# A change to a kernel

A Trainium2 kernel in raw Bass. Each change is traced through the code before it is run; then its result is given, and at the end why.

## The inputs

The reference program's inputs, by name, type and shape:

~~~text
x: float32 [1, 64, 128]
ctx_1024: float32 [1, 6272, 128]
L0_xattn_in_proj_weight: float32 [384, 128]
L0_xattn_in_proj_bias: float32 [384]
L0_xattn_out_proj_weight: float32 [128, 128]
L0_xattn_out_proj_bias: float32 [128]
L0_xattn_lambda_q1: float32 [4]
L0_xattn_lambda_k1: float32 [4]
L0_xattn_lambda_q2: float32 [4]
L0_xattn_lambda_k2: float32 [4]
L0_attn_w_q: float32 [128, 128]
L0_attn_w_k: float32 [128, 128]
L0_attn_w_v: float32 [128, 128]
L0_attn_w_o: float32 [128, 128]
L0_attn_rel_bias_table: float32 [32, 16]
L0_ffn_rw1: float32 [128, 512]
L0_ffn_rb1: float32 [512]
L0_ffn_rw2: float32 [512, 8]
L0_ffn_rb2: float32 [8]
L0_ffn_ew1: float32 [8, 128, 512]
L0_ffn_eb1: float32 [8, 512]
L0_ffn_ew2: float32 [8, 512, 128]
L0_ffn_eb2: float32 [8, 128]
~~~

## The kernel

This version passes the check below. Parts that the changes do not touch are left out, as marked.

~~~python
from contextlib import ExitStack
import numpy as np
import concourse.bass as bass
from concourse import mybir
F32 = mybir.dt.float32
F16 = mybir.dt.float16
U32 = mybir.dt.uint32
ALU = mybir.AluOpType
ACT = mybir.ActivationFunctionType
AX = mybir.AxisListType
P = 128
T = 64
S = 6272
D = 128
H = 16
HD = D // H
SUB = HD // 2
GROUPS = H // 2
GD = 2 * HD
BLK = 32
STK = 4 * GD
VW = HD + 1
KT = S // P
CHUNKS = 7
CK = S // CHUNKS
U = 2 * CHUNKS
UK = S // U
SCALE_IN = 16.0
MSCALE = SCALE_IN * SCALE_IN
MPAIR = float(np.array([MSCALE, MSCALE], np.float16).view(np.float32)[0])
EPS = 1e-5
LAMBDA_INIT = 0.8 - 0.6
E = 8
FH = 512
FC = FH // P
WSCALE = 16.0
N1 = FH + E * FH
N2 = E * FC * D
STAGE = 1024
N_BIAS = 6 * P
HALFROWS = 64
KROWS = 4 * HD
ROW0 = 32
MAX_ROW = (0, 96)
PAIRS = 13
NT = 4
COLS = 2 * T
RING = 3
PROBS = 8
KBUF = 3
CAUGHT_UP = 2
BIAS_AT = 4
SUMS_AT_ROW = (1, 2, 3, 4, 5, 6)
SUMS_AT = (11,)
UNITS_AT = ((1, 1, 1, 1, 1, 1, 2, 1, 1, 2, 1, 1), (1,) * 12, (0,) * 12)
VALUES_AT = ((0, 0, 0, 0, 2, 2, 1, 1, 1, 1, 1, 0), (2, 0, 1, 1, 1, 1, 1, 1, 1, 1, 1, 0), (2, 0, 1, 1, 1, 1, 1, 1, 1, 1, 1, 0))
SPLIT1 = 4 * CK
SECOND_AT = 5
PER_SLOT = 2 * PAIRS + 1
LAST_E = PER_SLOT * GROUPS - 1
RING_BANK = []
for e in range(LAST_E + 1):
    RING_BANK.append(min((4, 5, 6) if e <= PER_SLOT * (GROUPS - 1) else (4, 5, 6, 2, 3),
                         key=lambda b: max([n for n in range(e) if RING_BANK[n] == b], default=b - 8)))
ORDER = [(x.rstrip("0123456789"), int(x.lstrip("kvmqx") or 0)) for x in (
    "k0 k1 x k2 q0 k3 q1 k4 k5 k6 m0 k7 m1 k8 v0 m2 k9 m3 k10 v1 m4 k11 m5 k12 v2 m6 k13 m7 v3 "
    "m8 v4 m9 v5 m10 v6 m11 v7 m12 v8 m13 v9 m14 m15").split()]
UNITS = [x for x in ORDER if x[0] in "kv"]
FIRST_PASS1 = sum(1 for x in ORDER[:ORDER.index(("m", 1))] if x[0] in "kv")
UNIT_BANK = []
for n in range(len(UNITS)):
    allowed = (4, 5, 6, 7) if UNITS[n][0] == "v" else (4, 5, 6, 2, 3) if n < 5 else (4, 5, 6)
    UNIT_BANK.append(min(allowed, key=lambda b: max([m for m in range(n) if UNIT_BANK[m] == b], default=-1)))
WARM = 8
V_BLOCKS = 10
LATE_V = [(40, 4), (44, 4), (48, 1)]
IDLE = (7, 4, 6, 4, 7, 18, 2, 3)
A_COLS = dict(x=D, ident=P, bk=1, bq=GROUPS, maskq=4, wk=D, wv=D, wq=GROUPS * STK)
A_FIRST = A_COLS["x"] + A_COLS["ident"] + 1 + GROUPS + 4
B_COLS = dict(sel=2 * VW, vb=1, bo=D, lamq=2 * SUB, lamk=2 * SUB, wo=D, awq=D, awk=D, awv=D, awo=2 * D,
              maskk=H // 2, maskh=2, tri=E * E, flip=P, rw2=FC * E, ident2=T)
D_COLS = dict(table=H, onehot=2 * T - 1, spread=E * T, biases=N_BIAS, ones=P, rb2=E)
def offsets(cols):
    out, at = {}, 0
    for k, n in cols.items():
        out[k] = (at, at + n)
        at += n
    return out, at
A_AT, A_N = offsets(A_COLS)
B_AT, B_N = offsets(B_COLS)
D_AT, D_N = offsets(D_COLS)
def perceiver_layer(nc, a_in, ctx_in, b_in, w1_in, w2_in, d_in, bias_scratch, kparts_dram, out):
    with ExitStack() as ctx:
        def sb(name, shape, dt=F32):
            return ctx.enter_context(nc.sbuf_tensor(name, shape, dt))
        def sem(name):
            return ctx.enter_context(nc.semaphore(name))
# ... lines 98 to 107 left out
        qmax = sb("qmax", [P, 2, COLS], F16)
        qlow = sb("qlow", [P, GROUPS, T], F16)
        qpart = sb("qpart", [P, GROUPS, T], F16)
        pick = sb("pick", [P, STK])
        msub = sb("msub", [P, 2])
        mlow = sb("mlow", [P, 1])
        mlow16 = sb("mlow16", [P, 1])
        sexp = sb("sexp", [P, H // 2, T])
        vall = sb("vall", [P, KT, GROUPS, 2 * VW])
        probs = sb("probs", [P, PROBS, 2, NT, COLS])
        accs = sb("accs", [P, GROUPS, 2 * COLS])
        kf = accs[:, GROUPS // 2:GROUPS, :].rearrange("p g n -> p (g n)")[:, 0:2 * UK].rearrange("p (a n) -> p a n", a=2)
        wqp = sexp[:, :, :].rearrange("p h k -> p (h k)")
        w1p = kparts[:, :, :].rearrange("p a n -> p (a n)")[:, 0:2 * N1].rearrange("p (a n) -> p a n", a=2)
        w2p = ctxT[:, 0:N2].bitcast(F16).rearrange("p (a n) -> p a n", a=2)
        stage = ctxT[:, N2:N2 + 2 * STAGE].rearrange("p (a n) -> p a n", a=2)
        warm = sb("warm", [P, 512], F16)
        ident16 = sb("ident16", [P, P], F16)
        ident_m = sb("ident_m", [P, P])
# ... lines 127 to 154 left out
        relT = sb("relT", [H, 2 * T - 1])
# ... lines 156 to 184 left out
        def a_(k):
            return wa[:, A_AT[k][0]:A_AT[k][1]]
        def b_(k, n=P):
            return wb[0:n, B_AT[k][0]:B_AT[k][1]]
        def d_(k, n):
            return wd[0:n, D_AT[k][0]:D_AT[k][1]]
        ident = a_("ident")
        p1 = ctx.enter_context(nc.psum_tensor("p1", [P, 2, 2, 512], F32))
        ring = ctx.enter_context(nc.psum_tensor("ring", [P, RING, 512], F32))
        acc = ctx.enter_context(nc.psum_tensor("acc", [P, 512], F32))
        sums_ps = acc[:, 0:2 * COLS].rearrange("p (s n) -> p s n", s=2)
        a_in_s = sem("a_loaded")
        b_in_s = sem("b_loaded")
        d_in_s = sem("d_loaded")
        w_in = [sem(f"weights_staged{n}") for n in range(2)]
        w_scaled = sem("weights_scaled")
        w_high = sem("weights_high_part")
        w_split = sem("weights_split")
        table_in = sem("spare_set")
        warm_set = sem("warm_set")
        kst_set = [sem(f"keys_constant_rows{n}") for n in range(KBUF)]
# ... lines 206 to 232 left out
        unit_full = sem("projection_in_psum")
        k_read = sem("keys_out_of_psum")
        v_read = sem("values_out_of_psum")
        khi_odd = sem("keys_high_part_odd")
        klo_even = sem("keys_low_part_even")
        klo_odd = sem("keys_low_part_odd")
        p1_full = sem("pass1_full")
        p1_empty = sem("pass1_reduced")
        m_ready = sem("negmax_ready")
        ring_full = sem("ring_entry_full")
        ring_read = sem("ring_entry_read")
        probs_free = sem("probs_used")
        acc_saved = sem("sums_saved")
        lam_s = sem("lambda_steps")
        lam_e = sem("lambda_exp")
        coef_done = sem("coef_done")
        vbt_done = sem("vbt_done")
        xbo_done = sem("xbo_done")
        vbd_zero = sem("vbd_zeroed")
        po_ps = sem("attention_sums_in_psum")
        norm_s = sem("normalise_steps")
        attn_done = sem("attn_done")
# ... lines 255 to 299 left out
        rel_sb = sem("rel_in_sbuf")
        rel_out = sem("rel_in_dram")
        rel_in = sem("rel_spread")
        block = ctx.enter_context(nc.Block())
        def entry(g, p, s):
            return PER_SLOT * g + 1 + 2 * p + s + (p == PAIRS - 1 and g < GROUPS - 1)
        def row_entry(g):
            return PER_SLOT * g - 2 if g else 0
        def stacked(g):
            return 32 * (g // KBUF + (g % KBUF == 2))
        def tiles_of(p):
            return range(NT * p, min(NT * p + NT, KT))
        def bank(i):
            return p1[:, i // 2, i % 2, :] if i < 4 else ring[:, i - 4, :] if i < 7 else acc[:, :]
        def rows(s):
            return slice(ROW0 + KROWS * s, ROW0 + KROWS * s + KROWS)
        def tile(s):
            return slice(HALFROWS * s, HALFROWS * s + HALFROWS)
        def by_rows(ap):
            return ap.rearrange("p (c s d a) -> p s d c a", c=2, s=2, a=2)
# ... lines 320 to 324 left out
        def two_experts(n):
            return bank((7, 6, 0, 1)[n])[:, (0, 2, 0, 0)[n] * D:(1, 3, 1, 1)[n] * D]
        def scores(n):
            return bank((6, 1)[n])[:, 0:4 * T]
        def by_head(n):
            return scores(n).rearrange("p (h k) -> p h k", h=4)
        def q_psum(g0, g1):
            return bank(7 if g0 else 0)[:, T * g0:T * g1].rearrange("p (g t) -> p g t", g=g1 - g0)
        SPLITS = [(p, n, min(n + STAGE, total)) for p, total in enumerate((N1, N2)) for n in range(0, total, STAGE)]
        ALL_READ = LAST_E + 1
        def unit_read(engine, i):
            kind, u = UNITS[i]
            if kind == "v":
                engine.wait_ge(v_read, u + 1)
            elif u % 2 == 0:
                engine.wait_ge(klo_even, u // 2 + 1)
            else:
                engine.wait_ge(k_read, u + 1)
        def bank_read(engine, b, n=len(UNITS)):
            used = [i for i in range(n) if UNIT_BANK[i] == b]
            if used:
                unit_read(engine, used[-1])
        def sums(pe, g):
            pe.wait_ge(acc_saved, g + 1)
            for h in range(2):
                i = 2 * g + h
                last = pe.matmul(po[:, i, :], accs[:, g, COLS * h:COLS * h + COLS],
                                 b_("sel")[:, VW * h:VW * h + VW], start=False, stop=True, skip_group_check=True)
            return last
        def mixture_bias(pe, out, k, n0, n, start=True):
            pe.matmul(out[:, n0:n0 + n], bparts[:, P * k:P * k + P], spread16[:, n0:n0 + n], start=start, stop=False,
                      skip_group_check=True)
        def experts_bias(pe, n):
            pe.matmul(two_experts(n), spread16[:, 2 * T * n:2 * T * n + 2 * T], bparts[:, P * 5:P * 5 + P],
                      start=(n != 1), stop=False, skip_group_check=True)
        def keep_clock(pe, n):
            for _ in range(n):
                pe.matmul(bank(3)[:, 0:P], warm[:, 0:P], warm[:, 0:P], start=True, stop=True)
        def add_to_bank(pe, out, x):
            pe.matmul(out, ident[0:T, 0:T], x, start=True, stop=False, skip_group_check=True)
        def split_products(pe, out, w, x):
            for wn in range(2):
                for xn_ in range(2):
                    last = pe.matmul(out, w(wn), x(xn_), start=False, stop=True, skip_group_check=True)
            return last
        def tail_pe(pe):
            sums(pe, GROUPS - 1).then_inc(po_ps, 1)
            pe.wait_ge(xbo_done, 1)
            add_to_bank(pe, x1_ps, xbo[:, :])
# ... lines 374 to 378 left out
            pe.wait_ge(attnT_done, 1)
            pe.matmul(x1_ps, attnT[:, :], b_("wo"), start=False, stop=True, skip_group_check=True).then_inc(proj1_ps, 1)
            pe.wait_ge(ring_read, ALL_READ)
            pe.wait_ge(rel_in, 32)
            for n in range(2):
# ... lines 384 to 397 left out
            for n in range(2):
                pe.wait_ge(qk_done, n + 1)
                pe.matmul(scores(n), qTs[:, :, :].rearrange("p a t -> p (a t)"),
                          kbd[:, 4 * n:4 * n + 4, :].rearrange("p h k -> p (h k)"),
                          start=False, stop=True, skip_group_check=True).then_inc(sc_ps, 1)
            add_to_bank(pe, x2_ps, x1[:, :])
            keep_clock(pe, IDLE[5])
# ... lines 405 to 440 left out
            add_to_bank(pe, y_bank, x2[:, :])
            pe.wait_ge(w_split, len(SPLITS))
            pe.wait_ge(xnT_done, 4)
            for f in range(FC):
# ... lines 445 to 447 left out
            def expert_hidden(b):
                for n in range(8):
                    k = FH + (8 * b + n) * P
                    last = split_products(pe, bank(b)[:, T * n:T * n + T],
                                          lambda m: w1p[:, m, k:k + P], lambda m: x2T[:, m, :])
                last.then_inc(he_ps, 1)
# ... lines 454 to 485 left out
            pe.wait_ge(ymix_done, 4)
            pe.matmul(y_bank, b_("ident2"), ymix[:, :], start=False, stop=True, skip_group_check=True).then_inc(y_ps, 1)
        def tail_act(act):
            act.wait_ge(ln_s, 4 + 1)
            nc.scalar.copy(x1[:, :], x1_ps).then_inc(x1_done, 1)
            act.wait_ge(qk_ps, 1)
            for half in range(2):
                nc.scalar.activation(qTs[:, half, :], bank(4)[:, 0:T], ACT.Copy,
                                     scale=b_("maskh")[:, half:half + 1]).then_inc(qT_done, 1)
            act.wait_ge(vbd_zero, 1)
            act.wait_ge(v_ps, 1)
            for h2 in range(2):
                r = T * h2
# ... lines 499 to 501 left out
            for n in range(2):
                act.wait_ge(ssub_done, n + 1)
                nc.scalar.activation(sexp[:, 4 * n:4 * n + 4, :], ssub[:, 4 * n:4 * n + 4, :],
                                     ACT.Exp).then_inc(sexp_done, 1)
# ... lines 506 to 524 left out
        def deviation(pool, n):
            pool.wait_ge(ln_s, 4 * n + 3)
            nc.gpsimd.tensor_tensor(rstd[:, :], veps[:, :], power[:, :], ALU.pow).then_inc(ln_s, 1)
        def layer_norm(dve, x_ps, x, x_done, n):
            nc.vector.bn_stats(stats[:, :], x_ps).then_inc(ln_s, 1)
            dve.wait_ge(ln_s, 4 * n + 1)
            nc.vector.bn_aggr(mv[:, :], stats[:, :]).then_inc(ln_s, 1)
            dve.wait_ge(ln_s, 4 * n + 2)
            nc.vector.tensor_scalar(veps[:, :], mv[:, 1:2], EPS, None, ALU.add).then_inc(ln_s, 1)
            dve.wait_ge(x_done, 1)
            dve.wait_ge(ln_s, 4 * n + 4)
            nc.vector.tensor_scalar(xn[:, :], x, mv[:, 0:1], rstd[:, 0:1],
                                    ALU.subtract, ALU.mult).then_inc(xn_done, 1)
        def tail_dve(dve):
# ... lines 539 to 586 left out
            def low_hidden(b):
                dve.wait_ge(hs_done, b + 1)
                nc.vector.scalar_tensor_tensor(out=hs[:, b, 1, :], in0=bank(b), scalar=0.0, in1=hs[:, b, 0, :],
                                               op0=ALU.max, op1=ALU.subtract).then_inc(hl_done, 1)
# ... lines 591 to 603 left out
            dve.wait_ge(gate_s, 6)
            nc.vector.tensor_tensor(ahead[:, :, :], gt[:, :, :], eqt[:, :, :], ALU.add).then_inc(gate_s, 1)
            dve.wait_ge(gate_s, 7)
            nc.vector.tensor_reduce(rank[:, :], ahead[:, :, :], AX.X, ALU.add).then_inc(gate_s, 1)
            low_hidden(0)
            dve.wait_ge(gate_s, 8)
# ... lines 610 to 612 left out
            dve.wait_ge(gate_s, 9)
            nc.vector.tensor_reduce(den[:, :], sel2[:, :], AX.X, ALU.add).then_inc(gate_s, 1)
            dve.wait_ge(gate_s, 10)
            nc.vector.reciprocal(rden[:, :], den[:, :]).then_inc(gate_s, 1)
# ... lines 617 to 625 left out
            dve.wait_ge(eo_ps, 1)
            nc.vector.tensor_scalar(ymix[:, :], two_experts(0), gate2[:, 0:1], None, ALU.mult).then_inc(ymix_done, 1)
            for n in range(1, 4):
                dve.wait_ge(eo_ps, n + 1)
                dve.wait_ge(ymix_done, n)
                nc.vector.scalar_tensor_tensor(out=ymix[:, :], in0=two_experts(n), scalar=gate2[:, n:n + 1], in1=ymix[:, :],
                                               op0=ALU.mult, op1=ALU.add).then_inc(ymix_done, 1)
            dve.wait_ge(y_ps, 1)
            nc.vector.tensor_copy(y[:, :], y_bank).then_inc(y_done, 1)
        def load_context(engine, c):
            engine.dma_start(ctxT[:, CK * c:CK * c + CK], ctx_in[:, CK * c:CK * c + CK]).then_inc(ctx_in_s[c], 16)
        @block.sync
        def _(sp):
            def stack_part(g, a, k0, k1, keys, done):
                dst = kst[ROW0 + a:ROW0 + 2 * KROWS:2, g % KBUF, k0:k1]
                src = keys[GD * g:GD * g + GD, a, k0:k1].unsqueeze(1).to_broadcast([GD, 2, k1 - k0])
                sp.dma_start(dst, src).then_inc(done, 16)
            def spread_keys(c):
                k0, k1 = CK * c, CK * c + CK
                sp.dma_start(kparts_dram[:, :, k0:k1], kparts[:, :, k0:k1]).then_inc(k_out[c], 16)
            def stack_second_group(n):
                k0, k1 = SPLIT1 * n, (SPLIT1, S)[n]
                for c in range(k0 // CK, k1 // CK):
                    sp.wait_ge(k_out[c], 16)
                for a in range(2):
                    stack_part(1, a, k0, k1, kparts_dram, kst1_in[n])
            A_WV, A_WQ = A_AT["wv"][0], A_AT["wq"][0]
            for s0, s1, s in ((0, A_WV, a_in_s), (A_WQ, A_N, wq_in)):
                sp.dma_start(wa[:, s0:s1], a_in[:, s0:s1]).then_inc(s, 16)
            for c in range(2, CHUNKS):
                load_context(sp, c)
            sp.dma_start(wa[:, A_WV:A_WQ], a_in[:, A_WV:A_WQ]).then_inc(wv_in, 16)
            sp.wait_ge(kst_set[0], 1)
            for c in range(CHUNKS):
                sp.wait_ge(k_read, 2 * c + 1)
                sp.wait_ge(khi_odd, c + 1)
                stack_part(0, 0, CK * c, CK * c + CK, kparts, kst0_in[c])
                sp.wait_ge(klo_even, c + 1)
                sp.wait_ge(klo_odd, c + 1)
                stack_part(0, 1, CK * c, CK * c + CK, kparts, kst0_in[c])
                spread_keys(c)
                if c == SECOND_AT:
                    sp.wait_ge(kst_set[1], 1)
                    stack_second_group(0)
            stack_second_group(1)
            sp.wait_ge(kst_set[2], 1)
            for a in range(2):
                stack_part(2, a, 0, S, kparts_dram, kst_in[2])
            sp.dma_start(wb[:, :], b_in).then_inc(b_in_s, 16)
            sp.dma_start(wd[:, :], d_in).then_inc(d_in_s, 16)
            for g in range(GROUPS - KBUF):
                sp.wait_ge(ring_full, entry(g, PAIRS - 1, 1) + 1)
                for a in range(2):
                    stack_part(g + KBUF, a, 0, S, kparts_dram, kst_in[g % KBUF])
            sp.wait_ge(rel_sb, 1)
            sp.dma_start(bias_scratch, relT[:, :]).then_inc(rel_out, 16)
            sp.wait_ge(rel_out, 16)
            n = 2 * T - 1
            for half in range(2):
                src = bass.AP(bias_scratch.tensor, bias_scratch.offset + half * (H // 2) * n,
                              [[1, T], [n, H // 2], [1, T]])
                sp.dma_start(relb[T * half:T * half + T, :, :], src).then_inc(rel_in, 16)
            sp.wait_ge(y_done, 1)
            sp.dma_start(out, y[:, :]).then_inc(out_done, 16)
            sp.wait_ge(out_done, 16)
        @block.gpsimd
        def _(pool):
# ... lines 693 to 720 left out
            for c in range(CHUNKS):
                pool.wait_ge(kst0_in[c], 32)
                pool.wait_ge(k_out[c], 16)
            pool.wait_ge(v_read, V_BLOCKS + len(LATE_V))
            def load(n):
                p, k0, k1 = SPLITS[n]
                pool.dma_start(stage[:, n % 2, 0:k1 - k0], (w1_in, w2_in)[p][:, k0:k1]).then_inc(w_in[n % 2], 16)
            load(0)
            load(1)
            for n, (p, k0, k1) in enumerate(SPLITS):
                part = (w1p, w2p)[p]
                w = stage[:, n % 2, 0:k1 - k0]
                pool.wait_ge(w_in[n % 2], 16 * (n // 2 + 1))
                nc.gpsimd.tensor_scalar(w, w, WSCALE, None, ALU.mult).then_inc(w_scaled, 1)
                pool.wait_ge(w_scaled, n + 1)
                nc.gpsimd.tensor_copy(part[:, 0, k0:k1], w).then_inc(w_high, 1)
                pool.wait_ge(w_high, n + 1)
                nc.gpsimd.tensor_tensor(part[:, 1, k0:k1], w, part[:, 0, k0:k1], ALU.subtract).then_inc(w_split, 1)
                if n + 2 < len(SPLITS):
                    pool.wait_ge(w_split, n + 1)
# ... lines 741 to 743 left out
            pool.wait_ge(d_in_s, 16)
            pool.wait_ge(w_split, len(SPLITS))
            nc.gpsimd.memset(bparts[:, :].bitcast(U32), 0).then_inc(bias_s, 1)
            nc.gpsimd.memset(spread16[:, :].bitcast(U32), 0).then_inc(bias_s, 1)
# ... lines 748 to 751 left out
            pool.wait_ge(bias_s, 4)
            nc.gpsimd.tensor_copy(spread16[both, :], d_("spread", 2 * BLK)).then_inc(bias_s, 1)
            nc.gpsimd.tensor_copy(bparts[both, :], bscaled[:, :]).then_inc(bias_s, 1)
            pool.wait_ge(bias_s, 6)
# ... lines 756 to 761 left out
        def _(act):
            for c in range(2):
                load_context(act, c)
            act.wait_ge(table_in, 1)
            nc.scalar.activation(spare[:, :], spare[:, :], ACT.Exp)
            def save_values(t0, nt, src):
                dst = vall[:, t0:t0 + nt, :, :].rearrange("p t g (h v) -> p t (g h) v", v=VW)[:, :, :, 0:HD]
                nc.scalar.copy(dst, src.rearrange("p (t h v) -> p t h v", t=nt, v=HD)).then_inc(v_read, 1)
            act.wait_ge(wk_done, 2)
            for kind, u in ORDER:
                if kind in "kv":
                    i = UNITS.index((kind, u))
                    act.wait_ge(unit_full, i + 1)
                if kind == "k" and u % 2 == 0:
                    nc.scalar.activation(kparts[:, 0, UK * u:UK * u + UK], bank(UNIT_BANK[i])[:, 0:UK],
                                         ACT.Identity, bias=bk16[:, :]).then_inc(k_read, 1)
                elif kind == "k":
                    if u >= 4:
                        act.wait_ge(klo_odd, u // 2 - 1)
                    nc.scalar.activation(kf[:, u // 2 % 2, :], bank(UNIT_BANK[i])[:, 0:UK],
                                         ACT.Identity, bias=bk16[:, :]).then_inc(k_read, 1)
                elif kind == "v":
                    save_values(NT * u, NT, bank(UNIT_BANK[i]))
                elif (kind, u) == ("q", 1):
                    act.wait_ge(q_ps, 2)
                    act.wait_ge(qmask, 3)
                    nc.scalar.activation(qlow[:, 1:GROUPS, :], q_psum(1, GROUPS), ACT.Copy,
                                         scale=mlow16[:, 0:1]).then_inc(q_low, 1)
            def max_row(g):
                act.wait_ge(ring_full, row_entry(g) + 1)
                nc.scalar.copy(qmax[:, g % 2, :], bank(RING_BANK[row_entry(g)])[:, 0:COLS]).then_inc(ring_read, 1)
            def exponents(g, p):
                q = PAIRS * g + p
                n = len(tiles_of(p))
                for s in range(2):
                    e = entry(g, p, s)
                    act.wait_ge(ring_full, e + 1)
                    nc.scalar.activation(probs[:, q % PROBS, s, 0:n, :],
                                         bank(RING_BANK[e])[:, 0:n * COLS].rearrange("p (i n) -> p i n", n=COLS),
                                         ACT.Exp, scale=SUB ** -0.5 / MSCALE).then_inc(ring_read, 1)
            def save_sums(g):
                act.wait_ge(probs_free, PAIRS * (g + 1))
                nc.scalar.copy(accs[:, g, :], acc[:, 0:2 * COLS]
                               ).then_inc(acc_saved, 1)
            max_row(0)
            for g in range(GROUPS):
                for p in range(PAIRS):
                    if p == PAIRS - 1 and g < GROUPS - 1:
                        max_row(g + 1)
                    exponents(g, p)
                    if g == 0 and p < len(LATE_V):
                        t0, nt = LATE_V[p]
                        act.wait_ge(unit_full, len(UNITS) + p + 1)
                        save_values(t0, nt, bank(7)[:, 0:nt * D])
                    if g > 0 and p == 0:
                        save_sums(g - 1)
                    if g == GROUPS - 1 and p == 5:
                        act.wait_ge(lam_s, 2)
                        nc.scalar.activation(lame[:, :], lamd[:, :], ACT.Exp).then_inc(lam_e, 1)
            save_sums(GROUPS - 1)
            tail_act(act)
        @block.vector
        def _(dve):
# ... lines 825 to 828 left out
            nc.vector.bn_stats(stats[:, :], a_("x")[0:T, :]).then_inc(ln_s, 1)
            nc.vector.tensor_scalar(bk16[:, :], a_("bk"), SCALE_IN, None, ALU.mult).then_inc(wk_done, 1)
            dve.wait_ge(ln_s, 1)
            nc.vector.bn_aggr(mv[:, :], stats[:, :]).then_inc(ln_s, 1)
            dve.wait_ge(ln_s, 2)
            nc.vector.tensor_scalar(veps[:, :], mv[:, 1:2], EPS, None, ALU.add).then_inc(ln_s, 1)
            nc.vector.tensor_copy(pick[:, :].rearrange("p (s d c a) -> p s d c a", s=2, c=2, a=2),
                                  by_rows(ident[:, 0:STK])).then_inc(pick_done, 1)
            nc.vector.tensor_scalar(wk16[:, :], a_("wk"), SCALE_IN, None, ALU.mult).then_inc(wk_done, 1)
            by_sub = ident[:, ROW0:ROW0 + 2 * KROWS].rearrange("p (s a r) -> p a s r", s=2, a=2)
            nc.vector.tensor_reduce(msub[:, :], by_sub, AX.XY, ALU.add).then_inc(qmask, 1)
            nc.vector.tensor_reduce(mlow[:, :], ident.rearrange("p (n c) -> p n c", c=4)[:, :, 2:4], AX.XY,
                                    ALU.add).then_inc(qmask, 1)
            dve.wait_ge(qmask, 2)
            nc.vector.tensor_scalar(mlow16[:, :], mlow[:, :], SCALE_IN, None, ALU.mult).then_inc(qmask, 1)
            dve.wait_ge(ln_s, 4)
            nc.vector.tensor_scalar(xn[:, :], a_("x")[0:T, :], mv[:, 0:1], rstd[:, 0:1],
                                    ALU.subtract, ALU.mult).then_inc(xn_done, 1)
            def split_queries(g0, g1, done):
                nc.vector.scalar_tensor_tensor(out=qpart[:, g0:g1, :], in0=q_psum(g0, g1), scalar=SCALE_IN,
                                               in1=qlow[:, g0:g1, :], op0=ALU.mult, op1=ALU.subtract).then_inc(done, 1)
            def chunk_max(n):
                g, u = n // U, n % U
                dve.wait_ge(p1_full, n + 1)
                nc.vector.tensor_reduce(mx[:, g % 2, :, u], p1[:, n % 2, :, 0:UK], AX.X, ALU.max).then_inc(p1_empty, 1)
                if u == U - 1:
                    dve.wait_ge(p1_empty, n + 1)
                    if g > 1:
                        dve.wait_ge(ring_read, row_entry(g - 2) + 1)
                    nc.vector.tensor_reduce(negmax[:, g % 2, MAX_ROW[0]:MAX_ROW[1] + 1:MAX_ROW[1] - MAX_ROW[0]],
                                            mx[:, g % 2, :, :], AX.X, ALU.max, negate=True).then_inc(m_ready, 1)
            dve.wait_ge(nm_zero, 1)
            for kind, u in ORDER:
                if kind == "k" and u % 2 == 0:
                    dve.wait_ge(k_read, u + 1)
                    nc.vector.scalar_tensor_tensor(
                        out=kparts[:, 1, UK * u:UK * u + UK], in0=bank(UNIT_BANK[UNITS.index(("k", u))])[:, 0:UK],
                        scalar=bk16[:, 0:1], in1=kparts[:, 0, UK * u:UK * u + UK],
                        op0=ALU.add, op1=ALU.subtract).then_inc(klo_even, 1)
                elif kind == "x":
                    dve.wait_ge(wq_in, 16)
# ... lines 870 to 885 left out
                elif (kind, u) == ("q", 1):
                    dve.wait_ge(q_low, 1)
                    split_queries(1, GROUPS, q_part)
                    nc.vector.tensor_copy(ident16[:, :], ident).then_inc(id16_done, 1)
                    nc.vector.tensor_scalar(ident_m[:, :], ident, 1.0 / MSCALE, None, ALU.mult).then_inc(idm_done, 1)
                elif kind == "m":
                    chunk_max(u)
            for n in range(1 + max(u for k, u in ORDER if k == "m"), U * GROUPS):
                chunk_max(n)
            dve.wait_ge(b_in_s, 16)
            nc.vector.tensor_tensor(lamp[:, :, :].rearrange("p a b -> p (a b)"), b_("lamq"), b_("lamk"),
                                    ALU.mult).then_inc(lam_s, 1)
            dve.wait_ge(lam_s, 1)
            nc.vector.tensor_reduce(lamd[:, :], lamp[:, :, :], AX.X, ALU.add).then_inc(lam_s, 1)
            nc.vector.memset(coef[0:T, :], 1.0 - LAMBDA_INIT).then_inc(coef_done, 1)
            nc.vector.tensor_tensor(xbo[:, :], a_("x")[0:T, :], b_("bo", T), ALU.add).then_inc(xbo_done, 1)
            dve.wait_ge(rel_ps, 1)
            nc.vector.tensor_copy(relT[:, :], bank(1)[0:H, 0:2 * T - 1]).then_inc(rel_sb, 1)
            dve.wait_ge(lam_e, 1)
            nc.vector.tensor_tensor(lamx[:, :], lame[:, 1:2], lame[:, 0:1], ALU.subtract).then_inc(lam_s, 1)
            dve.wait_ge(lam_s, 3)
            nc.vector.tensor_scalar(coef2[:, :], lamx[:, :], -LAMBDA_INIT, 1.0 - LAMBDA_INIT,
                                    ALU.add, ALU.mult).then_inc(lam_s, 1)
            dve.wait_ge(lam_s, 4)
            nc.vector.tensor_copy(coef[T:P, :], coef2[T:P, :]).then_inc(coef_done, 1)
            nc.vector.scalar_tensor_tensor(out=vbt[:, :], in0=coef2[:, :], scalar=1.0 - LAMBDA_INIT, in1=b_("vb"),
                                           op0=ALU.add, op1=ALU.mult).then_inc(vbt_done, 1)
            tail_dve(dve)
        @block.tensor
        def _(pe):
            def project_keys(u):
                i = UNITS.index(("k", u))
                bank_read(pe, UNIT_BANK[i], i)
                pe.wait_ge(ctx_in_s[u // 2], 16)
                pe.matmul(bank(UNIT_BANK[i])[:, 0:UK], wk16[:, :], ctxT[:, UK * u:UK * u + UK],
                          start=True, stop=True).then_inc(unit_full, 1)
            def project_values(t0, nt, dst):
                if t0 == 0:
                    pe.wait_ge(wv_in, 16)
                for t in range(nt):
                    k = P * (t0 + t)
                    last = pe.matmul(dst[:, P * t:P * t + P], ctxT[:, k:k + P], a_("wv"), start=True, stop=True)
                last.then_inc(unit_full, 1)
            def project_queries(g0, g1):
                for g in range(g0, g1):
                    for s in range(2):
                        c = STK * g + KROWS * s
                        last = pe.matmul(q_psum(g0, g1)[rows(s), g - g0, :], wqp[:, c:c + KROWS], xnT[:, :], start=False, stop=True,
                                         skip_group_check=True)
                last.then_inc(q_ps, 1)
            def pass1(n):
                g, u = n // U, n % U
                if g == 0 and u % 2 == 0:
                    pe.wait_ge(kst0_in[u // 2], 32)
                elif g == 1 and UK * u in (0, SPLIT1):
                    pe.wait_ge(kst1_in[UK * u // SPLIT1], 32)
                elif g > 1 and u == 0:
                    pe.wait_ge(kst_in[g % KBUF], stacked(g))
                if n == 0:
                    pe.wait_ge(q0_done, 1)
                if n == 1:
                    bank_read(pe, 2, FIRST_PASS1)
                    bank_read(pe, 3, FIRST_PASS1)
                elif n == U:
                    pe.wait_ge(q_done, 1)
                if n > 1:
                    pe.wait_ge(p1_empty, n - 1)
                for s in range(2):
                    last = pe.matmul(p1[:, n % 2, s, 0:UK], qraw[tile(s), g, :],
                                     kst[tile(s), g % KBUF, UK * u:UK * u + UK], start=True, stop=True)
                last.then_inc(p1_full, 1)
            def max_row(g):
                e = row_entry(g)
                if g == 0:
                    bank_read(pe, RING_BANK[e])
                    pe.wait_ge(id16_done, 1)
                    pe.wait_ge(idm_done, 1)
                else:
                    entry_free(e)
                dst = bank(RING_BANK[e])[:, 0:COLS]
                pe.matmul(dst, ident16[:, :], qraw[:, g, :], start=True, stop=False, skip_group_check=True)
                pe.wait_ge(m_ready, g + 1)
                pe.matmul(dst, negmax[:, g % 2, :], ident_m[:, :], start=False, stop=True,
                          skip_group_check=True).then_inc(ring_full, 1)
            def entry_free(e):
                used = [n for n in range(e) if RING_BANK[n] == RING_BANK[e]]
                if used:
                    pe.wait_ge(ring_read, used[-1] + 1)
                elif RING_BANK[e] < 4:
                    pe.wait_ge(p1_empty, U * GROUPS)
                else:
                    bank_read(pe, RING_BANK[e])
            def logits(g, p, s, i):
                t = NT * p + i
                return pe.matmul(bank(RING_BANK[entry(g, p, s)])[:, COLS * i:COLS * i + COLS],
                                 kst[tile(s), g % KBUF, P * t:P * t + P], qmax[tile(s), g % 2, :],
                                 start=True, stop=True)
            def values(g, p):
                q = PAIRS * g + p
                pe.wait_ge(ring_read, entry(g, p, 1) + 1)
                if (g, p) == (0, 0):
                    pe.wait_ge(ones_set, 1)
                    pe.wait_ge(v_read, V_BLOCKS + len(LATE_V))
                elif p == 0:
                    pe.wait_ge(acc_saved, g)
                for i, t in enumerate(tiles_of(p)):
                    if t < KT - 1:
                        row = BLK * (t % 4)
                        last = pe.matmul(sums_ps[row:row + 2 * VW, :, :], vall[:, t, g, :],
                                         probs[:, q % PROBS, :, i, :], start=(t < 4), stop=(t >= KT - 5),
                                         skip_group_check=True)
                    else:
                        for j in range(4):
                            row = BLK * ((t + j) % 4)
                            k = slice(T * (j % 2), T * (j % 2) + T)
                            last = pe.matmul(sums_ps[row:row + 2 * VW, j // 2, k], vall[:, t, g, :],
                                             probs[:, q % PROBS, j // 2, i, k], start=False, stop=True,
                                             skip_group_check=True)
                last.then_inc(probs_free, 1)
            pe.wait_ge(warm_set, 1)
            for n in range(WARM):
                pe.matmul(bank(0), warm[:, 0:P], warm[:, :], start=True, stop=True)
            for n in (0, 7):
                pe.matmul(bank(n), warm[:, 0:P], warm[:, :], start=True, stop=False, skip_group_check=True)
            pe.wait_ge(pick_done, 1)
            for g0, g1 in ((0, 1), (1, GROUPS)):
                for s in range(2):
                    pe.matmul(q_psum(g0, g1)[rows(s), :, :], pick[:, KROWS * s:KROWS * s + KROWS],
# ... lines 1014 to 1030 left out
                        pe.wait_ge(wqp0_done, 1)
                        pe.wait_ge(xnT_done, 1)
                    else:
                        pe.wait_ge(wqp_done, GROUPS - 1)
                    project_queries(*((0, 1), (1, GROUPS))[u])
                else:
                    pass1(u)
            max_row(0)
            issued = 1 + max(u for k, u in ORDER if k == "m")
            waiting, summed = [], 0
            def units(n):
                nonlocal issued
                for _ in range(min(n, U * GROUPS - issued)):
                    pass1(issued)
                    issued += 1
            def next_values(n):
                for _ in range(n):
                    values(*waiting.pop(0))
            for g in range(GROUPS):
                kind = 0 if g == 0 else 2 if g == GROUPS - 1 else 1
                pe.wait_ge(ring_read, row_entry(g) + 1)
                for p in range(PAIRS - 1):
                    entry_free(entry(g, p, 0))
                    for i in range(2):
                        logits(g, p, 0, i)
                    if g > 0 and p == CAUGHT_UP:
                        next_values(1)
                    entry_free(entry(g, p, 1))
                    for s, i in ((1, 0), (0, 2), (1, 1), (0, 3)):
                        last = logits(g, p, s, i)
                    last.then_inc(ring_full, 1)
                    for i in (2, 3):
                        last = logits(g, p, 1, i)
                    last.then_inc(ring_full, 1)
                    waiting.append((g, p))
                    units(UNITS_AT[kind][p])
                    if g == GROUPS - 1 and p == BIAS_AT:
                        pe.wait_ge(p1_empty, U * GROUPS)
                        pe.wait_ge(d_in_s, 16)
                        pe.matmul(bank(1)[0:H, 0:2 * T - 1], d_("table", 32), d_("onehot", 32),
                                  start=True, stop=True).then_inc(rel_ps, 1)
                        pe.wait_ge(b_in_s, 16)
                    if g == GROUPS - 1 and p in SUMS_AT:
                        sums(pe, summed)
                        summed += 1
                    next_values(VALUES_AT[kind][p])
                    if g == 0 and p < len(LATE_V):
                        t0, nt = LATE_V[p]
                        if p > 0:
                            pe.wait_ge(v_read, V_BLOCKS + p)
                        else:
                            bank_read(pe, 7)
                        project_values(t0, nt, bank(7))
                if g < GROUPS - 1:
                    max_row(g + 1)
                    if g in SUMS_AT_ROW:
                        sums(pe, summed)
                        summed += 1
                    units(1)
                next_values(1)
                for s in range(2):
                    entry_free(entry(g, PAIRS - 1, s))
                    logits(g, PAIRS - 1, s, 0).then_inc(ring_full, 1)
                waiting.append((g, PAIRS - 1))
                if g == 0:
                    next_values(1)
                units(1)
            while waiting:
                values(*waiting.pop(0))
            tail_pe(pe)
def _buckets():
    half, exact, far = 16, 8, 128
    out = []
    for d in range(1 - T, T):
        n = abs(d)
        large = exact + int(np.float32(np.log(np.float32(max(n, 1)) / np.float32(exact)))
                            / np.float32(np.log(far / exact)) * np.float32(half - exact))
        out.append((half if d > 0 else 0) + (n if n < exact else min(large, half - 1)))
    return out
def _pack(cols, total, rows, parts):
    a = np.zeros((rows, total), np.float32)
    for k, v in parts.items():
        a[0:v.shape[0], cols[k][0]:cols[k][1]] = v
    return a
def kernel(**inputs):
# ... lines 1116 to 1118 left out
    L = "L0_"
    inw, inb = i[L + "xattn_in_proj_weight"].T, i[L + "xattn_in_proj_bias"]
    r = np.arange(P)
    row = np.arange(STK) % (2 * GD) // 2
# ... lines 1123 to 1138 left out
    onehot = (np.arange(32)[:, None] == np.array(_buckets())[None, :])
    a = _pack(A_AT, A_N, P, dict(x=i["x"][0], ident=np.eye(P), bk=inb[D:2 * D, None], bq=inb[0:D][dims.T],
                                 maskq=maskq, wk=inw[:, D:2 * D], wv=inw[:, 2 * D:3 * D], wq=inw[:, 0:D][:, dims.ravel()]))
    b = _pack(B_AT, B_N, P, dict(
        sel=sel, vb=inb[2 * D:, None], ident2=np.tile(np.eye(T), (2, 1)),
# ... lines 1144 to 1152 left out
    for row in (0, BLK):
# ... lines 1154 to 1165 left out
    args = [nc.dram_tensor(k, v.shape, F32, kind="ExternalInput").ap() for k, v in arrays.items()]
    scratch = nc.dram_tensor("relative_bias", (H, 2 * T - 1), F32, kind="Internal").ap()
    kparts = nc.dram_tensor("key_parts", (D, 2, S), F16, kind="Internal").ap()
    out = nc.dram_tensor("out_dram", (T, D), F32, kind="ExternalOutput").ap()
# ... lines 1170 to 1173 left out
~~~

## The check

Each version is built for the chip and then run in the instruction-level simulator with its race detector on. The run must end, and the outputs must be finite and agree with the reference within bounds. A version can fail by a data race, a semaphore race, a deadlock, NaN or inf, wrong values, a read of memory that it has not written, or a refusal by the build. The simulator fills memory that was never written with NaN and refuses most reads of bytes that still belong to an earlier tile. The race detector takes semaphore waits and drains, with what follows from them, as order. Queue order serves between TensorE's matmuls and transposes, except in the row-tile case below; on another engine it does not order a compute instruction's write after an earlier compute instruction's read, whatever the distance. It also counts as data races, when nothing orders them, two engines on one PSUM bank and 32-partition quadrant, reads included; two matmuls from different row tiles of one tiling mode into one bank and quadrant; and two Pool instructions in which different Q7 cores both read or both write the same 16 partitions, the cores being counted from each operand's start partition. A wait on an engine's compute instruction covers its earlier compute instructions. Most reads of SBUF or PSUM bytes last written under another tensor's name are refused, padding included.

## Change 1, to the kernel above

~~~diff
--- before.py
+++ after.py
@@ -49,22 +49,26 @@
 PROBS = 8
 KBUF = 3
 CAUGHT_UP = 2
-BIAS_AT = 4
-SUMS_AT_ROW = (1, 2, 3, 4, 5, 6)
-SUMS_AT = (11,)
+BIAS_AT = 1
+SUMS_AT_ROW = (2, 3, 4, 5, 6)
+SUMS_AT = (5, 9)
 UNITS_AT = ((1, 1, 1, 1, 1, 1, 2, 1, 1, 2, 1, 1), (1,) * 12, (0,) * 12)
-VALUES_AT = ((0, 0, 0, 0, 2, 2, 1, 1, 1, 1, 1, 0), (2, 0, 1, 1, 1, 1, 1, 1, 1, 1, 1, 0), (2, 0, 1, 1, 1, 1, 1, 1, 1, 1, 1, 0))
+VALUES_AT = ((0, 0, 0, 0, 2, 2, 1, 1, 1, 1, 1, 0), (2, 0, 1, 1, 1, 1, 1, 1, 1, 1, 1, 0),
+             (0, 2, 0, 2, 0, 2, 0, 2, 0, 2, 0, 2))
 SPLIT1 = 4 * CK
 SECOND_AT = 5
 PER_SLOT = 2 * PAIRS + 1
 LAST_E = PER_SLOT * GROUPS - 1
+LAST_SLOT = LAST_E + 1 - 2 * PAIRS
 RING_BANK = []
 for e in range(LAST_E + 1):
-    RING_BANK.append(min((4, 5, 6) if e <= PER_SLOT * (GROUPS - 1) else (4, 5, 6, 2, 3),
-                         key=lambda b: max([n for n in range(e) if RING_BANK[n] == b], default=b - 8)))
+    if e < LAST_SLOT:
+        RING_BANK.append(min((4, 5, 6), key=lambda b: max([n for n in range(e) if RING_BANK[n] == b], default=b - 8)))
+    else:
+        RING_BANK.append((e - LAST_SLOT) % 6)
 ORDER = [(x.rstrip("0123456789"), int(x.lstrip("kvmqx") or 0)) for x in (
-    "k0 k1 x k2 q0 k3 q1 k4 k5 k6 m0 k7 m1 k8 v0 m2 k9 m3 k10 v1 m4 k11 m5 k12 v2 m6 k13 m7 v3 "
-    "m8 v4 m9 v5 m10 v6 m11 v7 m12 v8 m13 v9 m14 m15").split()]
+    "k0 k1 x k2 q0 k3 q1 k4 k5 k6 m0 k7 m1 k8 v0 k9 m2 m3 k10 v1 k11 m4 m5 k12 v2 k13 m6 m7 v3 v4 "
+    "m8 m9 v5 v6 m10 m11 v7 v8 m12 m13 v9 m14 m15").split()]
 UNITS = [x for x in ORDER if x[0] in "kv"]
 FIRST_PASS1 = sum(1 for x in ORDER[:ORDER.index(("m", 1))] if x[0] in "kv")
 UNIT_BANK = []
@@ -790,6 +794,15 @@
             def max_row(g):
                 act.wait_ge(ring_full, row_entry(g) + 1)
                 nc.scalar.copy(qmax[:, g % 2, :], bank(RING_BANK[row_entry(g)])[:, 0:COLS]).then_inc(ring_read, 1)
+            def wide_exponents(g, p):
+                q = PAIRS * g + p
+                n = len(tiles_of(p))
+                e = entry(g, p, 1)
+                b = RING_BANK[e] - 1
+                src = p1[:, b // 2, :, 0:n * COLS] if b < 4 else ring[:, b - 4:b - 2, 0:n * COLS]
+                act.wait_ge(ring_full, e + 1)
+                nc.scalar.activation(probs[:, q % PROBS, :, 0:n, :], src.rearrange("p s (i n) -> p s i n", n=COLS),
+                                     ACT.Exp, scale=SUB ** -0.5 / MSCALE).then_inc(ring_read, 2)
             def exponents(g, p):
                 q = PAIRS * g + p
                 n = len(tiles_of(p))
@@ -808,7 +821,7 @@
                 for p in range(PAIRS):
                     if p == PAIRS - 1 and g < GROUPS - 1:
                         max_row(g + 1)
-                    exponents(g, p)
+                    (wide_exponents if g == GROUPS - 1 else exponents)(g, p)
                     if g == 0 and p < len(LATE_V):
                         t0, nt = LATE_V[p]
                         act.wait_ge(unit_full, len(UNITS) + p + 1)
@@ -900,7 +913,7 @@
             nc.vector.memset(coef[0:T, :], 1.0 - LAMBDA_INIT).then_inc(coef_done, 1)
             nc.vector.tensor_tensor(xbo[:, :], a_("x")[0:T, :], b_("bo", T), ALU.add).then_inc(xbo_done, 1)
             dve.wait_ge(rel_ps, 1)
-            nc.vector.tensor_copy(relT[:, :], bank(1)[0:H, 0:2 * T - 1]).then_inc(rel_sb, 1)
+            nc.vector.tensor_copy(relT[:, :], bank(6)[0:H, 0:2 * T - 1]).then_inc(rel_sb, 1)
             dve.wait_ge(lam_e, 1)
             nc.vector.tensor_tensor(lamx[:, :], lame[:, 1:2], lame[:, 0:1], ALU.subtract).then_inc(lam_s, 1)
             dve.wait_ge(lam_s, 3)
@@ -1053,7 +1066,7 @@
                     entry_free(entry(g, p, 0))
                     for i in range(2):
                         logits(g, p, 0, i)
-                    if g > 0 and p == CAUGHT_UP:
+                    if 0 < g < GROUPS - 1 and p == CAUGHT_UP:
                         next_values(1)
                     entry_free(entry(g, p, 1))
                     for s, i in ((1, 0), (0, 2), (1, 1), (0, 3)):
@@ -1065,9 +1078,9 @@
                     waiting.append((g, p))
                     units(UNITS_AT[kind][p])
                     if g == GROUPS - 1 and p == BIAS_AT:
-                        pe.wait_ge(p1_empty, U * GROUPS)
+                        pe.wait_ge(ring_read, LAST_SLOT)
                         pe.wait_ge(d_in_s, 16)
-                        pe.matmul(bank(1)[0:H, 0:2 * T - 1], d_("table", 32), d_("onehot", 32),
+                        pe.matmul(bank(6)[0:H, 0:2 * T - 1], d_("table", 32), d_("onehot", 32),
                                   start=True, stop=True).then_inc(rel_ps, 1)
                         pe.wait_ge(b_in_s, 16)
                     if g == GROUPS - 1 and p in SUMS_AT:
~~~

### Trace

1. The diff in order.
- `BIAS_AT` 4→1; `SUMS_AT_ROW` loses 1; `SUMS_AT` becomes (5, 9): timing of the relative-bias matmul and of `sums` (`po`, `accs`).
- `VALUES_AT[2]`: timing of `values` in group 7 (`probs`, `acc`, `probs_free`).
- `LAST_SLOT`, `RING_BANK`: group 7 entries take banks 0 to 5.
- `ORDER`: `m` items move (PE, ACT and DVE startup).
- `wide_exponents`: one ACT instruction over two banks, `ring_read` +2, used for g = 7.
- `relT` copy and its matmul: bank 1→6, wait `ring_read >= LAST_SLOT`.
- The `CAUGHT_UP` values call is skipped in group 7.

2. Constants. HD = 8, VW = 9, KROWS = 32, KT = 49, U = 14, U*GROUPS = 112, PER_SLOT = 27, LAST_E = 215, LAST_SLOT = 190. `entry(7,p,s)` = 190+2p+s. `row_entry(7)` = 187, `entry(6,12,0)` = 188, `entry(6,12,1)` = 189. So 190 is exactly the first group 7 logits entry. Below it the bank is 4+e%3: 187→5, 188→6, 189→4, as before. From 190: (0,1), (2,3), (4,5), then repeat; p = 12 has 214→0, 215→1.

3. Are UNITS or UNIT_BANK altered by the new `ORDER`? With `m` removed both strings give k0..k8 v0 k9 k10 v1 k11 k12 v2 k13 v3..v9. Before m1 there are still k0..k7, so FIRST_PASS1 = 8. Each item 0..15 of `m` occurs once and in order.

4. Can the moved `m` items form a cycle? PE and DVE walk the same list. Banks by hand: k8→4, v0→7, k9→5, k10→6, v1→4, k11→5, k12→6, v2→7, k13→4, v3→5, v4→6.
- PE v1 needs `klo_even` 5 (k8); DVE reaches k8 after m1, which PE issued earlier.
- PE k12 needs `klo_even` 6 (k10); DVE reaches k10 after m2, m3, already issued by PE.
- v4 needs k12's low part, after m4, m5, also earlier on PE.
- m12/m13 need chunk 6, and k13 precedes them. m14 needs `kst1_in[0]`, fed at c == 5 from chunks 0 to 3.
ACT skips `m`, so its sequence is unchanged. The Pool part of this phase is left out. On the printed lines every wait points backwards.

5. Are banks 0 to 3 free when entries 190 to 193 write them? `entry_free` finds no earlier user and takes `pe.wait_ge(p1_empty, U * GROUPS)`. Pass-1 supply: 16 in ORDER, 16 in group 0, 14 per group after: 102 after group 5, and the rest in group 6. All 112 are issued, and `m_ready` 8 needed them already. The DVE reads of `p1` are finished before the first logits there.

6. Later reuse. e = 194 (bank 4) waits `ring_read` 190; 195 (bank 5) waits 188; 196 (bank 0) waits 191; 197 waits 192. ACT's count is 190 after `exponents(6,12)`, then 192, 194, and so on. A wait at 191 is met by the step to 192, whose instruction has read both banks. At the last pair, 214 waits 209 and 215 waits 210; pair 9's step gives 210. All increments of `ring_read` are ACT's, in its own order, so no competing increment can meet a wait.

7. Does the wide read cover finished data and the right banks? It waits `ring_full >= e+1` with e the s = 1 entry; the s = 0 increment precedes it on PE. b = RING_BANK[e]-1 is 0, 2 or 4: `p1[:,0]`, `p1[:,1]`, `ring[:,0:2]`. Shapes: source [128,2,n,128], destination `probs[:, q%8, :, 0:n, :]` the same, for n = 4 and for n = 1 at p = 12. That is at most 1024 elements per partition, fp32 from PSUM to SBUF. The page "Advanced Engine Details and Errata" of the Trainium skill says trn2 allows one instruction to read several PSUM banks.

8. Is `.then_inc(ring_read, 2)` accepted? The overview page of the Trainium skill says compute semaphores increment by 1. The semaphore notes say they can increment by 1, and `then_inc` takes a count. Nothing printed tests the count, so this stays an unresolved build risk, not a demonstrated refusal.

9. Does the new value schedule protect `probs`? ACT has no explicit wait on slot q-8; PE order must place `values(q-8)` before logits q. Queue length: after group 0 it is 2, and each of groups 1 to 6 ends at 2. Group 7 starts with (6,11), (6,12):
- p0: 3. p1: 4, pop two →2. p2: 3. p3: 4, pop (7,0), (7,1) →2.
- The pattern repeats to p11, leaving (7,10), (7,11); one pops before the last logits, then the rest drain.
At most 3 are outstanding before a new pair, well below 8.

10. Could `save_sums(6)` deadlock ACT? ACT runs pair (7,0), then waits `probs_free` 91, which comes from `values(6,12)` at PE p = 1. Before that PE needs only `p1_empty` 112, `ring_read` up to 190, `d_in_s` and `b_in_s`. SP issues both loads before its group loop. At p = 3, e = 196 needs pair 0's read, and `values(7,0)` needs `acc_saved` 7; then `values(7,1)` needs 194. ACT supplies pair 0's read before that wait, and the rest after being released. `entry_free` at p = 4 needs 193, met by 194.

11. `sums`: 5+2 = 7 calls before the tail's eighth, matching GROUPS-1. The call at p = 5 is index 5 (`acc_saved` 6), at p = 9 index 6 (`acc_saved` 7). Could a PE write meet ACT reading bank 7, should `po` lie there? Both calls follow `values(7,0)`, which waited for `acc_saved` 7, and the next save waits `probs_free` 104. The row calls likewise fall after `values(g,0)`. `accs` columns are not rewritten in between. The declaration of `po` is left out.

12. Bias in bank 6. Its last user is entry 188, read when `ring_read` is 189; PE waits 190, so ACT's read and any row-tile write there are finished. Group 7 never uses bank 6. DVE waits `rel_ps` before copying [16,127] out. DVE gets there after all `chunk_max` calls, without needing later ACT work; ACT's `lam_s` 2 at p = 5 is produced before the `rel_ps` wait.

13. Can the tail overwrite bank 6 too early? `scores(0)` is bank 6, used after `pe.wait_ge(rel_in, 32)`, which follows `rel_out`, `rel_sb` and the copy. `values(7,12)` waits 216, releasing banks 0 to 5. The location of `x1_ps` and part of `tail_pe` are left out; if `x1_ps` were bank 6, only `xbo_done` would stand before its write. Nothing printed shows that.

14. Row tiles: in group 7 s = 0 takes even banks and s = 1 odd banks. Earlier users of banks 0 to 3 are separated by `p1_empty`, those of 4 and 5 by `ring_read`. PE never mixes two open row tiles in one bank.

15. Weighing: no printed line gives a race, a cycle or a wrong slot. The riskiest new access is the two-bank ACT read with its +2 step, closed by `act.wait_ge(ring_full, e + 1)` on the s = 1 entry and by `entry_free` on reuse. What remains is the increment of 2 and the unseen `x1_ps`. The forecast is a pass.

Verdict before the run: it passes the check (chance of passing: 84 in 100).

### Result

The version passed the check. It also gave the right result on a Trainium2 chip.

## Why change 1 passed

A near version failed with a data race:

~~~text
PsumBankConflict: PSUM bank conflict (core 0): Activation READ(acc) and the earlier PE WRITE(acc) both use PSUM bank 7, partitions 0-31, and nothing orders them: the earlier instruction is PE instruction #1547 and engine Activation is only synchronized with PE instructions through #1545.
Prior Instruction I-3324 :  PE Matmult out=[dt.float32@acc_set+265:[[512, 128], [1, 9]]] in=[dt.float32@wb_set+9:[[1229, 128], [1, 9]], dt.float32@accs_set+128:[[2048, 128], [1, 128]]] start_tensor_calc=False stop_tensor_calc=True tile_size=(128, 128) tile_position=(0, 0) 
[cut]
~~~

From that version to this one (the hunks that bear on the fault; 11 others are left out):

~~~diff
--- before.py
+++ after.py
@@ -47,14 +47,13 @@
 COLS = 2 * T
 RING = 3
-KEPT = 4
-PROBS = 4
-KEPT_AT = (0, 0, 1, 0, 1, 0, 1, 0, 1, 0, 0, 0)
+PROBS = 8
 KBUF = 3
 CAUGHT_UP = 2
 BIAS_AT = 1
 SUMS_AT_ROW = (2, 3, 4, 5, 6)
+SUMS_AT = (5, 9)
 UNITS_AT = ((1, 1, 1, 1, 1, 1, 2, 1, 1, 2, 1, 1), (1,) * 12, (0,) * 12)
-VALUES_AT = ((0, 0, 0, 0, 0, 0, 1, 1, 1, 1, 1, 0),
-             (2, 0, 1, 1, 1, 1, 1, 1, 1, 1, 1, 0), (0, 2, 0, 1, 1, 1, 1, 1, 1, 1, 1, 1))
+VALUES_AT = ((0, 0, 0, 0, 2, 2, 1, 1, 1, 1, 1, 0), (2, 0, 1, 1, 1, 1, 1, 1, 1, 1, 1, 0),
+             (0, 2, 0, 2, 0, 2, 0, 2, 0, 2, 0, 2))
 SPLIT1 = 4 * CK
 SECOND_AT = 5
@@ -808,16 +802,17 @@
                 src = p1[:, b // 2, :, 0:n * COLS] if b < 4 else ring[:, b - 4:b - 2, 0:n * COLS]
                 act.wait_ge(ring_full, e + 1)
-                nc.scalar.activation(probs[:, buffer(g, p), :, 0:n, :], src.rearrange("p s (i n) -> p s i n", n=COLS),
+                nc.scalar.activation(probs[:, q % PROBS, :, 0:n, :], src.rearrange("p s (i n) -> p s i n", n=COLS),
                                      ACT.Exp, scale=SUB ** -0.5 / MSCALE).then_inc(ring_read, 2)
             def exponents(g, p):
+                q = PAIRS * g + p
                 n = len(tiles_of(p))
                 for s in range(2):
                     e = entry(g, p, s)
                     act.wait_ge(ring_full, e + 1)
-                    nc.scalar.activation(probs[:, buffer(g, p), s, 0:n, :],
+                    nc.scalar.activation(probs[:, q % PROBS, s, 0:n, :],
                                          bank(RING_BANK[e])[:, 0:n * COLS].rearrange("p (i n) -> p i n", n=COLS),
                                          ACT.Exp, scale=SUB ** -0.5 / MSCALE).then_inc(ring_read, 1)
             def save_sums(g):
-                act.wait_ge(probs_free, PAIRS * (g + 1) - KEPT)
+                act.wait_ge(probs_free, PAIRS * (g + 1))
                 nc.scalar.copy(accs[:, g, :], acc[:, 0:2 * COLS]
                                ).then_inc(acc_saved, 1)
@@ -1061,5 +1051,5 @@
             max_row(0)
             issued = 1 + max(u for k, u in ORDER if k == "m")
-            waiting, summed, kept = [], 1, 0
+            waiting, summed = [], 0
             def units(n):
                 nonlocal issued
@@ -1086,27 +1076,23 @@
                         last = logits(g, p, 1, i)
                     last.then_inc(ring_full, 1)
-                    if (g, p) >= (0, KEPT):
-                        waiting.append((g, p))
+                    waiting.append((g, p))
                     units(UNITS_AT[kind][p])
                     if g == GROUPS - 1 and p == BIAS_AT:
+                        pe.wait_ge(ring_read, LAST_SLOT)
                         pe.wait_ge(d_in_s, 16)
-                        pe.wait_ge(ring_read, LAST_SLOT)
                         pe.matmul(bank(6)[0:H, 0:2 * T - 1], d_("table", 32), d_("onehot", 32),
                                   start=True, stop=True).then_inc(rel_ps, 1)
                         pe.wait_ge(b_in_s, 16)
+                    if g == GROUPS - 1 and p in SUMS_AT:
+                        sums(pe, summed)
+                        summed += 1
                     next_values(VALUES_AT[kind][p])
-                    if g == GROUPS - 1:
-                        for _ in range(KEPT_AT[p]):
-                            if kept == 0:
-                                pe.wait_ge(rel_sb, 1)
-                            values(0, kept, kept_ps, True)
-                            kept += 1
-                    for n, (at, t0, nt) in enumerate(LATE_V):
-                        if (g, p) == (0, at):
-                            if n > 0:
-                                pe.wait_ge(v_read, V_BLOCKS + n)
-                            else:
-                                bank_read(pe, 7)
-                            project_values(t0, nt, bank(7))
+                    if g == 0 and p < len(LATE_V):
+                        t0, nt = LATE_V[p]
+                        if p > 0:
+                            pe.wait_ge(v_read, V_BLOCKS + p)
+                        else:
+                            bank_read(pe, 7)
+                        project_values(t0, nt, bank(7))
                 if g < GROUPS - 1:
                     max_row(g + 1)
@@ -1125,6 +1111,4 @@
             while waiting:
                 values(*waiting.pop(0))
-            pe.wait_ge(kept_added, 1)
-            sums(pe, 0)
             tail_pe(pe)
 def _buckets():
~~~

The easiest place to break was `sums`: PE writes `po` into bank 7 (the message names the output `acc_set`) while ACT copies the running totals out of the same bank in `save_sums`. The deciding rule is in the message, and the PSUM page agrees: two engines on one bank and quadrant need an order between them, even at disjoint columns.

In this version the calls at `SUMS_AT = (5, 9)` come after `values(7, 0)`, which waited for `acc_saved` 7, so `save_sums(6)` has read. They come before `values(7, 12)`, whose increment brings `probs_free` to 104. `save_sums(7)` waits for that count, and the wait covers the earlier PE writes. The eighth call, in `tail_pe`, waits for `acc_saved` 8.

The near version started with `summed` at 1 and put `sums(pe, 0)` after `while waiting:`. There it waits only for `kept_added` 1 and `acc_saved` 1. `save_sums(7)` is released by the last `values`, so nothing ordered its read with those writes. The printed operands (`wb_set+9`, `accs_set+128`, output at 265) are the h = 1 matmul of g = 0. PE #1547 lies past #1545, likely the last values matmul. The ACT reader is likely `save_sums(7)`.

The trace in hindsight. The forecast was right. Step 11 decided it: it asked whether a PE write could meet ACT's read of bank 7, and closed it with `values(7,0)` waiting for `acc_saved` 7 and the next save waiting for `probs_free` 104. It assumed where `po` lies, since the declaration is left out; the message confirms it. The recounts hold: 102 pass-1 units after group 5, five row calls plus two, entries 190 to 215, and two pairs waiting after each of groups 0 to 6.

The result settles step 8: the build and the chip accepted `.then_inc(ring_read, 2)`, although the overview page gives 1 for compute semaphores. It also settles step 13's doubt over the unseen `x1_ps` as far as this run reaches. Step 4 left the Pool part open, and that phase finished.

To carry over. When a change moves matmuls that share a PSUM bank with an accumulator copied out by another engine, check that each lies after the wait for the previous copy and before the increment that releases the next, or waits for that next copy; disjoint columns do not help.
